# A change to a kernel

A Trainium2 kernel in Tile. Each change is traced through the code before it is run; then its result is given, and at the end why.

## The inputs

The reference program's inputs, by name, type and shape:

~~~text
x: float32 [4, 384, 32, 32]
L0_conv_x_proj_weight: float32 [4, 44, 384]
L0_conv_dt_projs_weight: float32 [4, 384, 12]
L0_conv_dt_projs_bias: float32 [4, 384]
L0_conv_A_logs: float32 [1536, 16]
L0_conv_Ds: float32 [1536]
L0_conv_ln_weight: float32 [384]
L0_conv_ln_bias: float32 [384]
L0_ffn_gate_w: float32 [384, 4]
L0_ffn_gate_b: float32 [4]
L0_ffn_w1: float32 [4, 384, 1536]
L0_ffn_b1: float32 [4, 1536]
L0_ffn_w2: float32 [4, 1536, 384]
L0_ffn_b2: float32 [4, 384]
L1_conv_w_qkv: float32 [512, 384]
L1_conv_w_out: float32 [384, 512]
L1_conv_b_out: float32 [384]
L1_ffn_c_fc_1: float32 [1536, 32]
L1_ffn_c_fc_2: float32 [1, 12]
L1_ffn_c_proj_1: float32 [32, 1536]
L1_ffn_c_proj_2: float32 [12, 1]
~~~

## The kernel

This version passes the check below. Parts that the changes do not touch are left out, as marked.

~~~python
from contextlib import ExitStack, nullcontext
import numpy as np
import concourse.bass as bass
import concourse.tile as tile
from concourse import mybir
from concourse.masks import make_identity
F32 = mybir.dt.float32
I32 = mybir.dt.int32
AF = mybir.ActivationFunctionType
ALU = mybir.AluOpType
AX = mybir.AxisListType
PSUM = bass.MemoryType.PSUM
DRAM = bass.MemoryType.DRAM
P = 128
B = 4
D = 384
DC = D // P
HW = 32
L = HW * HW
HF = 512
NH = L // HF
KG = 4
ORDER = (0, 1, 3, 2)
NS = 16
R = 12
XD = R + 2 * NS
XA = P // 2
XP = XA + XD
NE = 4
TOP = 2
HID = 1536
FC = HID // P
SLOT = 256
NROW = (TOP * L // P + NE - 1) * P
NFULL = TOP * L // SLOT
NHALF = (NROW - NFULL * SLOT) // P
NSLOT = NFULL + NHALF
HEADS = 8
HD = 64
LIMIT = 1e30
INNER = HEADS * HD
MB = L // P
DB = 32
NB = D // DB
NJ = P // DB
NG = NS // NJ
KR = 32
KJ = D // KR
_COLS = [
# ... lines 50 to 58 left out
COL = {}
# ... lines 60 to 63 left out
NCOL = _at
NARROW = {"kw": 8, "k12": 2, "k4": 5, "got": 1, "bb": 2}
WIDE = {"kw": 10, "k12": 3, "k4": 4, "got": 2, "bb": 2}
EXACT = {"kw": 4, "k12": 2, "k4": 4, "got": 2}
FORWARD = 20000
NARROW_BANKS = {"o": 1, "p": 3}
WIDE_BANKS = {"o": 2, "p": 6}
class Room:
    def __init__(self, tc, ctx, name, bufs):
        self.tc, self.name, self.bufs = tc, name, bufs
        self.sb = ctx.enter_context(tc.tile_pool(name=name, bufs=1, reuse_waits="tile"))
    def open_banks(self, ctx, banks):
        self.banks = banks
        self.ps = ctx.enter_context(
            self.tc.tile_pool(name=self.name + "_ps", bufs=1, space=PSUM, reuse_waits="tile")
        )
    def tile(self, shape, tag, name):
        return self.sb.tile(shape, F32, tag=tag, name=name, bufs=self.bufs.get(tag, 1))
    def bank(self, tag, name):
        return self.ps.tile([P, HF], F32, tag=tag, name=name, bufs=self.banks[tag])
def halves(i):
    return slice(i * HF, (i + 1) * HF)
class Body:
    def __init__(self, ctx, tc, a):
        self.tc, self.nc, self.a = tc, tc.nc, a
        nc = self.nc
        const = ctx.enter_context(tc.tile_pool(name="const", bufs=1))
        self.const = const
        nc.scalar.preload_act_table_set("natural_log_exp_and_others")
        self.cols = const.tile([P, NCOL], F32, tag="cols", name="cols")
        nc.scalar.dma_start(out=self.cols, in_=a["cols"])
        self.ident = const.tile([P, P], F32, tag="ident", name="ident")
        make_identity(nc, self.ident)
        self.ones = const.tile([P, P], F32, tag="ones", name="ones")
        nc.gpsimd.memset(self.ones, 1.0)
        self.eps5 = const.tile([P, 1], F32, tag="eps5", name="eps5")
        nc.gpsimd.memset(self.eps5, 1e-5)
        self.eps6 = const.tile([P, 1], F32, tag="eps6", name="eps6")
        nc.gpsimd.memset(self.eps6, 1e-6)
        self.minus1 = const.tile([P, 1], F32, tag="minus1", name="minus1")
        nc.gpsimd.memset(self.minus1, -1.0)
        self.c2mean = const.tile([P, 1], F32, tag="c2mean", name="c2mean")
# ... lines 106 to 108 left out
    def exp_again(self, ins):
        with self.tc.issue_after(ins), self.tc.high_priority():
            self.nc.scalar.preload_act_table_set("natural_log_exp_and_others")
    def inverse_root(self, out, var, eps, scale=1.0):
        self.nc.scalar.activation(out, var, AF.Ln, bias=eps, scale=scale)
        self.nc.scalar.activation(out, out, AF.Exp, scale=-0.5)
    def col(self, name, i):
        at = COL[name][0] + i
        return self.cols[:, at : at + 1]
    def layernorm(self, src, dst, eps, psum, work, parts=range(NH)):
        nc = self.nc
        for i in parts:
            sl = halves(i)
            mean = psum.tile([P, HF], F32, tag="ps", name="ln_mean")
# ... lines 123 to 129 left out
            for c in range(DC):
                sq = work.tile([P, HF], F32, tag="k2", name="ln_sq", bufs=6)
                nc.scalar.activation(sq, dst[:, c, sl], AF.Square)
                sqs.append(sq)
            var = psum.tile([P, HF], F32, tag="ps", name="ln_var")
# ... lines 135 to 139 left out
    def scan_layer(self, x1, between):
        nc, tc, a = self.nc, self.tc, self.a
        with ExitStack() as ctx:
            wp = ctx.enter_context(tc.tile_pool(name="s_w", bufs=1))
            work = ctx.enter_context(tc.tile_pool(name="s_work", bufs=1))
            dram = ctx.enter_context(tc.tile_pool(name="s_dram", bufs=3, space=DRAM))
            dap = ctx.enter_context(tc.tile_pool(name="s_da", bufs=2, space=PSUM))
            psum = ctx.enter_context(tc.tile_pool(name="s_ps", bufs=2, space=PSUM))
            wx = wp.tile([P, DC, KG // 2, XP], F32, tag="wx", name="wx")
            nc.scalar.dma_start(out=wx, in_=a["wx"].rearrange("(c p) k m -> p c k m", p=P))
            nega = wp.tile([P, KG * NB * NG], F32, tag="nega", name="nega")
# ... lines 151 to 153 left out
            dsum = wp.tile([P, DC], F32, tag="dsum", name="dsum")
# ... lines 155 to 158 left out
            sel = wp.tile([P, DB], F32, tag="sel", name="sel")
# ... lines 160 to 162 left out
            def start(b):
                x = work.tile([P, DC, L], F32, tag="u", name="u")
                src = a["x"][b].rearrange("(c p) l -> p c l", p=P)
                if b > 0:
                    nc.sync.dma_start(out=x, in_=src)
                    self.layernorm(x, x, self.eps6, psum, work)
                    return x
                for i in range(NH):
                    nc.sync.dma_start(out=x[:, :, halves(i)], in_=src[:, :, halves(i)])
                self.layernorm(x, x, self.eps6, psum, work, parts=[0])
                return x
            def finish(b, y, i):
                self.layernorm(y, y, self.eps5, psum, work, parts=[i])
                for c in range(DC):
# ... lines 177 to 181 left out
                    x = work.tile([P, HF], F32, tag="k2", name="x", bufs=6)
# ... lines 183 to 201 left out
            for n, unit in enumerate(units):
# ... lines 203 to 205 left out
                if n + 1 < len(units):
# ... lines 207 to 209 left out
                    project = self.project(units[n + 1], us[nb], wx, work, dram, psum, ahead)
                    next(project)
                if n % NH == 0:
                    carry = wp.tile([P, NB * NG], F32, tag=f"carry{n // NH % 2}", name="carry")
                if k == 0 and i == 0:
                    y = work.tile([P, DC, L], F32, tag="y", name="y")
                for c in range(DC):
                    acc = psum.tile([P, HF], F32, tag="ps", name="acc")
                    for _ in self.chunk(
                        unit, n % NH == 0, c, fed, carry, nega, sel, acc, work, dap
                    ):
                        next(project, None)
                    if k % 2 == 0:
                        ys = y[:, c, halves(i)]
                        out = acc
                    else:
                        w = slice(i * (HW // NH), (i + 1) * (HW // NH))
                        ys = y[:, c, :].rearrange("p (h w) -> p h w", h=HW)[:, :, w]
                        out = acc.rearrange("p (w h) -> p h w", h=HW)
                    if k == 0:
                        nc.vector.scalar_tensor_tensor(
                            ys, us[b][:, c, halves(i)], dsum[:, c : c + 1], out, op0=ALU.mult, op1=ALU.add
                        )
                    else:
                        nc.vector.tensor_add(ys, ys, out)
                if k == ORDER[-1]:
                    self.under_way.setdefault(b, fed[2])
                    finish(b, y, i)
                    if n + 1 == len(units) or units[n + 1][0] != b:
                        between(b)
    def project(self, unit, u, wx, work, dram, psum, made):
        nc, a = self.nc, self.a
# ... lines 242 to 244 left out
        def rows_of(c):
            if by_cols:
                return u[:, c, :].rearrange("p (h w) -> p h w", h=HW)[:, :, w]
            return u[:, c, halves(i)]
        def to_rows(ap):
            return ap.rearrange("p (w h) -> p h w", h=HW) if by_cols else ap
        def part(c):
            if by_cols:
                return u[:, c, :].rearrange("p (h w) -> p w h", h=HW)[:, w, :]
            return u[:, c, halves(i)]
        def split(ap):
            return ap.rearrange("p (w h) -> p w h", h=HW) if by_cols else ap
        def k2(name, shape=(P, HF)):
            return work.tile([*shape], F32, tag="k2", name=name, bufs=6)
# ... lines 259 to 261 left out
        if k < KG // 2:
            ps = psum.tile([P, HF], F32, tag="ps", name="xd_ps")
# ... lines 264 to 269 left out
            both = dram.tile([XP, HF], F32, tag=f"both{k}{i}", name="both")
            nc.sync.dma_start(out=both, in_=xd)
            self.kept[k, i] = both
        else:
            both = self.kept[k - KG // 2, i]
            nc.sync.dma_start(out=xd, in_=both)
        at = k // (KG // 2) * XA + R
# ... lines 277 to 279 left out
        for g in range(NG):
            bc = work.tile([P, 2, HF], F32, tag="bcs", name="bcs", bufs=5)
# ... lines 282 to 286 left out
        dd = dram.tile([2, D, HF], F32, tag="dd", name="dd")
        made += [bcs, dd]
        yield
        def begin(c):
            ps = psum.tile([P, HF], F32, tag="ps", name="dt_ps")
            nc.tensor.matmul(ps, wdt[:, c * P : (c + 1) * P], xd, start=True, stop=True)
            bias = self.col("dtb", k * DC + c)
            mag, one_e, lnw = k2("mag"), k2("one_e"), k2("lnw")
            relu = k2("relu") if b == 0 else ps
            nc.scalar.activation(mag, ps, AF.Abs, bias=bias)
            nc.scalar.activation(relu, ps, AF.Relu, bias=bias)
# ... lines 298 to 300 left out
            if b == 0:
                nc.scalar.activation(one_e, one_e, AF.Identity, bias=1.0, scale=-1.0)
                terms = [lnw, one_e, mag, relu]
                for t in terms:
                    nc.tensor.matmul(
                        ps, self.ident, t, start=(t is terms[0]), stop=(t is terms[-1])
                    )
            else:
                nc.scalar.activation(one_e, one_e, AF.Identity, bias=self.minus1)
            return ps, mag, one_e, lnw
        def behind(engine):
            if self.place_behind is None:
                return nullcontext()
            return self.tc.issue_after(self.place_behind[engine])
        for c in range(DC):
            ps, mag, one_e, lnw = begin(c)
            yield
            if b > 0:
                with behind("pool"):
                    nc.gpsimd.tensor_sub(mag, one_e, mag)
                    nc.gpsimd.tensor_sub(lnw, lnw, mag)
            yield
            d, du = mag, one_e
            rows = slice(c * P, (c + 1) * P)
            with behind("dve"):
                if b > 0:
                    nc.vector.tensor_add(ps, ps, lnw)
# ... lines 328 to 332 left out
    def chunk(self, unit, first, c, fed, carry, nega, sel, acc, work, dap):
# ... lines 334 to 337 left out
        for q in range(NJ // 2):
            pair = []
            at = c * P + q * 2 * DB
            for s in range(2):
                t = work.tile([P, 2, HF], F32, tag="dtr", name="dtr", bufs=7)
# ... lines 343 to 349 left out
        def run(ap):
            return ap[:, ::-1] if k >= 2 else ap
        last = 0 if k >= 2 else HF - 1
        for g in range(NG):
            bc = bcs[g]
            out = []
            for q in range(NJ // 2):
                bx = work.tile([P, 2, HF], F32, tag="bx", name="bx", bufs=6)
# ... lines 358 to 362 left out
                for j in range(2):
                    block = c * NJ + 2 * q + j
                    col = (k * NB + block) * NG + g
                    da = dap.tile([P, HF], F32, tag="da", name="da")
# ... lines 367 to 369 left out
                    hold = carry[:, at + j : at + j + 1]
                    h = bx[:, j, :] if q == 0 else da
                    nc.vector.tensor_tensor_scan(
                        run(h), run(da), run(bx[:, j, :]), 0.0 if first else hold,
                        ALU.mult, ALU.add,
                    )
                    if q == 1:
                        if first:
                            nc.vector.tensor_copy(hold, h[:, last : last + 1])
                        dve = nc.vector.tensor_mul(bx[:, j, :], h, cg).ins
                if q == 0:
                    if first:
                        for j in range(2):
                            nc.vector.tensor_copy(
# ... lines 384 to 396 left out
            self.place_behind = {"pool": pool, "dve": dve}
            yield
    def open_tail(self, ctx):
        nc, tc, a = self.nc, self.tc, self.a
        self.dram = ctx.enter_context(tc.tile_pool(name="t_dram", bufs=1, space=DRAM))
        self.x2 = [
            self.dram.tile([L, D], F32, tag=f"x2_{b}", name=f"x2_{b}") for b in range(B)
        ]
        self.sums = self.const.tile(
            [P, B, HEADS // 2, MB * 2, NH], F32, tag="sums", name="sums"
        )
        return Room(tc, ctx, "t", NARROW)
    def tail_batch(self, b, x1, room):
        if b == 0:
            self.moe_consts(room)
            self.route(b, x1, room)
        xc = self.first_layer(b, room)
        self.second_layer(b, xc, room, lambda: b + 2 < B and self.route(b + 1, x1, room))
    def first_layer(self, b, room):
        self.experts(b, self.slots, room)
        with self.tc.high_priority(offset=FORWARD):
            xt, xn = self.combine(b, *self.place, room)
            return self.prologue(xt, xn, room)
    def second_layer(self, b, xc, room, between):
        att = self.attention(xc, self.sums[:, b], room)
        between()
        with self.tc.high_priority(offset=FORWARD):
            self.last_layers(b, att, room)
    def overflow(self, room):
        nc = self.nc
        flag = self.const.tile([1, 1], I32, tag="flag", name="flag")
        top = room.tile([P, 1], "top", "top")
        nc.vector.tensor_reduce(
            top, self.sums.rearrange("p b t m i -> p (b t m i)"), AX.X, ALU.max
        )
        ps = room.bank("p", "top_ps")
        nc.tensor.matmul(ps[:1, :P], top, self.ident, start=True, stop=True)
        nc.vector.tensor_reduce(top[:1, :], ps[:1, :P], AX.X, ALU.max)
        nc.vector.tensor_scalar(flag, top[:1, :], LIMIT, None, op0=ALU.is_gt)
        return flag
    def tokens(self, b):
        return self.x2[b].rearrange("(m p) d -> p m d", p=P)
    def stats(self, xt, eps, room):
        nc = self.nc
        st = room.tile([P, MB, 6], "st", "st")
        mv = room.tile([P, MB, 2], "mv", "mv")
        rstd = room.tile([P, MB], "rstd", "rstd")
        for m in range(MB):
            nc.vector.bn_stats(st[:, m, :], xt[:, m, :])
            nc.vector.bn_aggr(mv[:, m, :], st[:, m, :])
        self.inverse_root(rstd, mv[:, :, 1], eps)
        return mv[:, :, 0], rstd
    def less_mean(self, mean, rstd, room, tag):
        less = room.tile([P, MB], tag, "less")
        ps = room.bank("p", "less_ps")[:, :MB]
        self.nc.scalar.copy(ps, rstd)
        self.nc.vector.scalar_tensor_tensor(less, mean, -1.0, ps, op0=ALU.mult, op1=ALU.mult)
        return less
    def moe_consts(self, room):
        nc, a, wp = self.nc, self.a, self.const
        turn = wp.tile([P, DC, P + NE], F32, tag="turn", name="turn")
        wg = turn[:, :, P:]
        nc.sync.dma_start(out=wg, in_=a["wg"].rearrange("(c p) e -> p c e", p=P))
        for c in range(DC):
            nc.vector.tensor_copy(turn[:, c, :P], self.ident)
        ps = room.bank("p", "wg_ps")
        for c in range(DC):
            nc.tensor.matmul(ps[:, :NE], self.ones, wg[:, c, :], start=(c == 0), stop=(c == DC - 1))
        for c in range(DC):
            nc.vector.scalar_tensor_tensor(
                wg[:, c, :], ps[:, :NE], -1.0 / D, wg[:, c, :], op0=ALU.mult, op1=ALU.add
            )
        self.turn = turn
        bg = wp.tile([P, NE], F32, tag="bg", name="bg")
        nc.sync.dma_start(out=bg, in_=a["bg"].partition_broadcast(P))
        self.bg = bg
        def count(name, shape, pattern, base=0, channel=0):
            i = wp.tile([P, *shape], I32, tag=name, name=name + "_i")
            nc.gpsimd.iota(i, pattern=pattern, base=base, channel_multiplier=channel)
            f = i.bitcast(F32)
            nc.vector.tensor_copy(f, i)
            return f
        before = count("before", [P], [[1, P]], channel=-1)
        nc.vector.tensor_scalar(before, before, 0.0, None, op0=ALU.is_gt)
        self.before = before
        lower = count("lower", [NE, NE], [[1, NE], [-1, NE]])
        nc.vector.tensor_scalar(lower, lower, 0.0, None, op0=ALU.is_gt)
        self.lower = lower
        self.full = count("full", [L // P], [[P, L // P]])
        self.slot_at = count("slot_at", [NSLOT], [[1, NSLOT]])
        size = NROW
        self.zero = wp.tile([P, P], F32, tag="zero", name="zero")
        nc.gpsimd.memset(self.zero, 0.0)
        self.rows, self.made = [], []
        for b in range(B):
            self.rows.append(self.dram.tile([size, D], F32, tag=f"rows{b}", name=f"rows{b}"))
            self.made.append(self.dram.tile([size, D], F32, tag=f"made{b}", name=f"made{b}"))
    def clear(self, b):
        nc = self.nc
        self.zeroed = []
        for at in range(0, NROW, P):
            ins = nc.sync.dma_start(
                out=self.rows[b][at : at + P, :].rearrange("p (c d) -> p c d", c=DC),
                in_=self.zero.unsqueeze(1).to_broadcast([P, DC, P]),
            ).ins
            self.depend(ins, self.under_way[b])
            self.zeroed.append(ins)
    def depend(self, later, earlier):
        self.tc.add_manual_dep(
            later, earlier.name,
            mybir.DependencyInfo(mybir.DependencyClass.Sync, mybir.DependencyReason.DATA),
            reason="order",
        )
    def route(self, b, x1, room):
        self.clear(b)
        with self.tc.high_priority(offset=FORWARD):
            self.place, self.slots = self.spread(b, x1, room)
    def spread(self, b, x1, room):
        nc = self.nc
        src = x1[b].rearrange("(c p) l -> p c l", p=P)
        st = room.tile([P, MB, 6], "r_st", "st")
        mv = room.tile([P, MB, 2], "r_mv", "mv")
        rstd = room.tile([P, MB], "r_rstd", "rstd")
        sc = room.tile([P, MB, NE], "sc", "sc")
        def evict(ps, xt, sc):
            ps = ps[:, :, : DC * (P + NE)].rearrange("p o (c e) -> p o c e", c=DC)
            nc.scalar.copy(xt.rearrange("p o (c e) -> p o c e", c=DC), ps[:, :, :, :P])
            nc.vector.tensor_reduce(
                sc, ps[:, :, :, P:].rearrange("p o c e -> p o e c"), AX.X, ALU.add
            )
        for m in [*range(MB // 2, MB, 2), *range(0, MB // 2, 2)]:
            x = room.tile([P, DC, 2 * P], "k4", "x")
            nc.sync.dma_start(out=x, in_=src[:, :, m * P : (m + 2) * P])
            xt = room.tile([P, 2, D], "k4", "xt")
            for o in range(2):
                ps = room.bank("p", "tt_ps")
                cols = slice(o * P, (o + 1) * P)
                for c in range(DC):
                    nc.tensor.matmul(
                        ps[:, c * (P + NE) : (c + 1) * (P + NE)], x[:, c, cols], self.turn[:, c, :],
                        start=True, stop=True,
                    )
                evict(ps.unsqueeze(1), xt[:, o : o + 1, :], sc[:, m + o : m + o + 1, :])
            for o in range(2):
                nc.vector.bn_stats(st[:, m + o, :], xt[:, o, :])
                nc.vector.bn_aggr(mv[:, m + o, :], st[:, m + o, :])
            nc.sync.dma_start(out=self.tokens(b)[:, m : m + 2, :], in_=xt)
        self.inverse_root(rstd, mv[:, :, 1], self.eps5)
        nc.vector.tensor_mul(sc, sc, rstd.unsqueeze(2).to_broadcast([P, MB, NE]))
        nc.vector.tensor_add(sc, sc, self.bg.unsqueeze(1).to_broadcast([P, MB, NE]))
        less = self.less_mean(mv[:, :, 0], rstd, room, "r_less")
        pos, gate, expert = self.places(sc, room)
        placed = []
        for m in range(MB):
            if m % 2 == 0:
                xt = room.tile([P, 2, D], "k4", "xt")
                nc.sync.dma_start(out=xt, in_=self.tokens(b)[:, m : m + 2, :])
            nc.scalar.activation(
                xt[:, m % 2, :], xt[:, m % 2, :], AF.Identity,
                bias=less[:, m : m + 1], scale=rstd[:, m : m + 1],
            )
            for k in range(TOP):
                put = nc.gpsimd.indirect_dma_start(
                    out=self.rows[b][:, :],
                    out_offset=bass.IndirectOffsetOnAxis(ap=pos[:, k, m : m + 1], axis=0),
                    in_=xt[:, m % 2, :], in_offset=None,
                ).ins
                for other in placed:
                    self.tc.declare_no_dep(put, other, reason="rows of different tokens")
                for other in self.zeroed:
                    self.depend(put, other)
                placed.append(put)
        return (pos, gate), (expert, placed)
    def places(self, sc, room):
        nc = self.nc
        nt = MB
        area = room.bank("o", "places")
        used_up = [0]
        def small(shape):
            lo = used_up[0]
            used_up[0] = lo + int(np.prod(shape[1:]))
            letters = "abcd"[: len(shape) - 1]
            return area[:, lo : used_up[0]].rearrange(
                f"p ({' '.join(letters)}) -> p {' '.join(letters)}",
                **dict(zip(letters, shape[1:])),
            )
        def over(v):
            return v.unsqueeze(2).to_broadcast([P, nt, NE])
# ... lines 585 to 595 left out
        above = room.tile(shape, "g_above", "g_above")
        same = small(shape)
        nc.vector.tensor_tensor(above, other, mine, op=ALU.is_gt)
        nc.vector.tensor_tensor(same, other, mine, op=ALU.is_equal)
        nc.vector.tensor_mul(same, same, self.lower.unsqueeze(1).to_broadcast(shape))
        nc.vector.tensor_add(above, above, same)
        rank = room.tile([P, nt, NE], "g_rank", "g_rank")
# ... lines 603 to 605 left out
        for k in range(TOP):
            nc.vector.tensor_scalar(chosen[:, k], number, float(k), None, op0=ALU.is_equal)
        nc.vector.tensor_scalar(rank, number, float(TOP), None, op0=ALU.is_lt)
        nc.vector.tensor_mul(prob, prob, rank)
        nc.vector.tensor_reduce(red, prob, AX.X, ALU.add)
        nc.vector.tensor_scalar_add(red, red, 1e-9)
        part = room.tile([P, nt], "g_red", "g_red")
        nc.vector.reciprocal(part, red)
        nc.vector.tensor_mul(sc, prob, over(part))
        ps = room.bank("p", "cnt_ps")
        n = nt * NE
        flat = rank.rearrange("p m e -> p (m e)")
# ... lines 618 to 621 left out
        run = room.tile([P, nt, NE], "g_run", "g_run")
# ... lines 623 to 628 left out
        need = room.tile([P, NE, ns], "g_need", "g_need")
# ... lines 630 to 634 left out
        blocks = room.tile([P, NE], "g_blocks", "g_blocks")
# ... lines 636 to 640 left out
        first = room.tile([P, 2, NE + 1], "g_first", "g_first")
        nc.vector.memset(first[:, :, :1], 0.0)
        for e in range(NE):
            nc.vector.tensor_add(first[:, :, e + 1], first[:, :, e], used[:, :, e])
        pairs, odd = first[:, 0], first[:, 1]
        more = room.tile([P, 1], "g_more", "g_more")
        nc.vector.tensor_scalar(more, pairs[:, NE:], float(NFULL), None, op0=ALU.is_gt)
        at = cnt[:, 0]
        nc.vector.tensor_add(at, at, run[:, :nt, :])
        full, back = room.tile([P, NE], "g_full", "g_full"), small([P, NE])
# ... lines 651 to 663 left out
        )
        nc.vector.tensor_scalar(full, used[:, 0], float(SLOT), None, op0=ALU.mult)
        ends = room.tile([P, nt, NE], "g_ends", "g_ends")
        nc.vector.tensor_tensor(
# ... lines 668 to 674 left out
        row = room.tile([P, nt, NE], "g_row", "g_row")
        nc.vector.tensor_add(row, at, ends)
        pick = room.tile([P, 2, TOP, nt, NE], "g_pick", "g_pick")
# ... lines 678 to 685 left out
        pos = room.sb.tile([P, TOP, nt], I32, tag="g_pos", name="g_pos", bufs=2)
        nc.vector.tensor_copy(pos, picked[:, 0])
        def later(n, before, name):
            flags = room.tile([P, n, NE - 1], "g_" + name, "g_" + name)
            nc.vector.tensor_tensor(
                flags, self.slot_at[:, :n].unsqueeze(2).to_broadcast([P, n, NE - 1]),
                before[:, 1:NE].unsqueeze(1).to_broadcast([P, n, NE - 1]), op=ALU.is_ge,
            )
            return flags
        ef = room.tile([P, NSLOT], "g_ef", "g_ef")
# ... lines 696 to 698 left out
        half = room.tile([P, 2, NHALF], "g_half", "g_half")
# ... lines 700 to 707 left out
        expert = room.sb.tile([P, NSLOT], I32, tag="g_expert", name="g_expert", bufs=2)
        nc.vector.tensor_copy(expert, ef)
        weight = room.tile([P, TOP, nt], "g_weight", "g_weight")
        nc.vector.tensor_copy(weight, picked[:, 1])
        return pos, weight, expert
    def experts(self, b, routed, room):
        nc, a = self.nc, self.a
        rows, made = self.rows[b], self.made[b]
        expert, placed = routed
        nw = 4
        wf = FC // nw
        def fetch(s):
            e = nc.values_load(
                expert[0:1, s : s + 1], engines=[mybir.EngineType.SP], min_val=0, max_val=NE - 1
            )
            one = bass.ds(e, 1)
            bb = room.tile([P, FC + D], "bb", "bb")
            nc.sync.dma_start(out=bb, in_=a["bb"][one].rearrange("e p x -> (e p) x"))
            w1, w2 = [], []
            for q in range(nw):
                w = room.tile([P, DC, wf * P], "kw", "w1")
# ... lines 729 to 734 left out
            for q in range(nw):
                w = room.tile([P, wf, D], "kw", "w2")
# ... lines 737 to 743 left out
        def extent(s):
            full = min(s, NFULL)
            return full * SLOT + (s - full) * P, SLOT if s < NFULL else P
        def gather(s):
            at, size = extent(s)
            xs = room.tile([P, size // P, D], "k4", "xs")
            got = nc.sync.dma_start(
                out=xs, in_=rows[at : at + size, :].rearrange("(t p) d -> p t d", p=P)
            ).ins
            for put in placed:
                self.depend(got, put)
            xc = room.tile([P, DC, size], "k4", "xc")
            for lo in range(0, DC, HF // size):
                ps = room.bank("p", "xc_ps").rearrange("p (r l) -> p r l", l=size)
                n = min(HF // size, DC - lo)
                for c in range(lo, lo + n):
                    for t in range(size // P):
# ... lines 761 to 763 left out
                        )
                nc.vector.tensor_copy(xc[:, lo : lo + n, :], ps[:, :n, :])
            return xc
        weights, xc = fetch(0), gather(0)
        for s in range(NSLOT):
            w1, w2, bb = weights
            at, size = extent(s)
            hs = room.tile([P, FC, size], "k12", "hs")
            n = HF // size
            for f in range(0, FC, n):
                ps = room.bank("p", "h_ps").rearrange("p (r l) -> p r l", l=size)
                for r in range(n):
                    for c in range(DC):
                        nc.tensor.matmul(
                            ps[:, r, :], w1[(f + r) // wf][:, c, (f + r) % wf * P : ((f + r) % wf + 1) * P],
                            xc[:, c, :], start=(c == 0), stop=(c == DC - 1),
                        )
                for r in range(n):
# ... lines 782 to 785 left out
            if s + 1 < NSLOT:
                weights, xc = fetch(s + 1), gather(s + 1)
            y = room.tile([P, size // P, D], "k4", "y")
            for t in range(size // P):
                out = room.bank("o", "y_ps")
                for f in range(FC):
                    nc.tensor.matmul(
# ... lines 793 to 795 left out
                nc.vector.tensor_add(y[:, t, :], out[:, :D], bb[:, FC:])
            queue = nc.sync if s + 1 < NSLOT else nc.scalar
            queue.dma_start(
                out=made[at : at + size, :].rearrange("(t p) d -> p t d", p=P), in_=y
            )
    def combine(self, b, pos, gate, room):
        nc = self.nc
        xt = room.tile([P, MB, D], "k12", "xt")
        nc.sync.dma_start(out=xt, in_=self.tokens(b))
        diag = []
        for k in range(TOP):
            d = room.tile([P, MB, P], "k4", "diag")
            nc.gpsimd.tensor_mul(
                d, self.ident.unsqueeze(1).to_broadcast([P, MB, P]),
                gate[:, k, :].unsqueeze(2).to_broadcast([P, MB, P]),
            )
            diag.append(d)
        got = []
        for m in range(MB):
            got.append(room.tile([P, TOP, D], "kw", "got"))
            for k in range(TOP):
                nc.gpsimd.indirect_dma_start(
                    out=got[m][:, k, :], out_offset=None, in_=self.made[b][:, :],
                    in_offset=bass.IndirectOffsetOnAxis(ap=pos[:, k, m : m + 1], axis=0),
                )
        for m in range(MB):
            ps = room.bank("p", "w_ps")[:, :D]
            for k in range(TOP):
                nc.tensor.matmul(
                    ps, diag[k][:, m, :], got[m][:, k, :], start=(k == 0), stop=(k == TOP - 1)
                )
            nc.vector.tensor_add(xt[:, m, :], xt[:, m, :], ps)
        nc.sync.dma_start(out=self.tokens(b), in_=xt)
        return xt, [got[m][:, 0, :] for m in range(MB)]
    def prologue(self, xt, xn, room):
        nc = self.nc
        mean, rstd = self.stats(xt, self.eps6, room)
        less = self.less_mean(mean, rstd, room, "less")
        for m in range(MB):
            nc.scalar.activation(
                xn[m], xt[:, m, :], AF.Identity, bias=less[:, m : m + 1], scale=rstd[:, m : m + 1]
            )
        xc = room.tile([P, DC, L], "k12", "xc")
        for i in range(NH):
            for c in range(DC):
                ps = room.bank("p", "tc_ps")
                for j in range(HF // P):
                    nc.tensor.transpose(
                        ps[:, j * P : (j + 1) * P], xn[i * (HF // P) + j][:, c * P : (c + 1) * P],
                        self.ident,
                    )
                nc.scalar.copy(xc[:, c, halves(i)], ps)
        return xc
    def attention(self, xc, sums, room):
        nc, a = self.nc, self.a
        def project(t):
            wq = room.tile([P, DC, P], "got", "wqkv")
            nc.sync.dma_start(
                out=wq, in_=a["wqkv"][:, t * P : (t + 1) * P].rearrange("(c p) e -> p c e", p=P)
            )
            w = room.tile([P, L], "kw", "w")
            for i in range(NH):
                ps = room.bank("p", "w_ps")
                for c in range(DC):
                    nc.tensor.matmul(
                        ps, wq[:, c, :], xc[:, c, halves(i)], start=(c == 0), stop=(c == DC - 1)
                    )
                nc.scalar.copy(w[:, halves(i)], ps)
            vt = room.tile([P, MB, P], "kw", "vt")
            for i in range(NH):
                ps = room.bank("p", "v_ps")
                for j in range(HF // P):
                    m = i * (HF // P) + j
                    nc.tensor.transpose(
                        ps[:, j * P : (j + 1) * P], w[:, m * P : (m + 1) * P], self.ident
                    )
                nc.scalar.copy(
                    vt[:, i * (HF // P) : (i + 1) * (HF // P), :].rearrange("p m e -> p (m e)"), ps
                )
            return w, vt
        def scores(t, w, i, j, before):
            ex = room.tile([P, 2, HF], "k4", "ex")
            banks, done = [room.bank("p", "s_ps") for _ in range(2)], []
            for o, ps in enumerate(banks):
                rows = slice(o * HD, (o + 1) * HD)
                ins = nc.tensor.matmul(
                    ps, w[rows, j * P : (j + 1) * P], w[rows, halves(i)], start=True, stop=True
                ).ins
                if o == 0 and before is not None:
                    self.depend(ins, before)
            for o, ps in enumerate(banks):
                done.append(nc.scalar.activation(
                    ex[:, o, :], ps, AF.Exp, scale=HD**-0.5,
                    accum_out=sums[:, t, 2 * j + o, i : i + 1],
                ).ins)
            return ex, done
        def divide(t, att):
            inv = room.tile([P, 2 * MB], "inv", "inv")
            nc.vector.tensor_reduce(inv, sums[:, t], AX.X, ALU.add)
            nc.vector.reciprocal(inv, inv)
            for i in range(NH):
                ps = room.bank("p", "bc_ps")
                for j in range(HF // P):
                    m = i * (HF // P) + j
                    for o in range(2):
                        at = 2 * m + o
                        nc.tensor.matmul(
                            ps[o * HD : (o + 1) * HD, j * P : (j + 1) * P],
                            inv[:, at : at + 1].to_broadcast([P, HD]), self.ident,
                            start=True, stop=True,
                        )
                nc.vector.tensor_mul(att[:, halves(i)], att[:, halves(i)], ps)
        steps = [(t, i, j) for t in range(HEADS // 2) for i in range(NH) for j in range(MB)]
        made = [project(0)]
        ahead = scores(0, made[0][0], 0, 0, None)
        atts = []
        for n, (t, i, j) in enumerate(steps):
            ex, (early, last) = ahead
            if i == 0 and j == 0:
                atts.append(room.tile([P, L], "kw", "att"))
                if t + 1 < HEADS // 2:
                    made.append(project(t + 1))
            if n + 1 < len(steps):
                t2, i2, j2 = steps[n + 1]
                ahead = scores(t2, made[t2][0], i2, j2, early)
            if j == 0:
                out = room.bank("o", "o_acc")
            for o in range(2):
                cols = slice(o * HD, (o + 1) * HD)
                ins = nc.tensor.matmul(
                    out[cols, :], made[t][1][:, j, cols], ex[:, o, :],
                    start=(j == 0), stop=(j == MB - 1),
                ).ins
                if o == 0:
                    self.depend(ins, last)
            if j == MB - 1:
                nc.scalar.copy(atts[t][:, halves(i)], out)
                if i == NH - 1:
                    divide(t, atts[t])
        return atts
    def last_layers(self, b, att, room):
        nc, a = self.nc, self.a
        nq = P // KR
        nt = INNER // P
        wa = room.tile([P, nt - 1, D], "kw", "wa")
        nc.sync.dma_start(out=wa, in_=a["wa"].rearrange("p (t d) -> p t d", d=D))
        wb = room.tile([P, 2, D], "kw", "wb")
        nc.sync.dma_start(out=wb, in_=a["wb"].rearrange("p (t d) -> p t d", d=D))
        wc = room.tile([P, 3, D], "kw", "wc")
        nc.sync.dma_start(out=wc, in_=a["wc"].rearrange("p (t d) -> p t d", d=D))
        wz = wb[:, 1, :]
        nc.vector.tensor_scalar(wz, wz, self.c2mean, None, op0=ALU.subtract)
        fc1 = wc[:, 0, :].rearrange("p (q m) -> p q m", m=P)
        pj1 = wc[:, 1, :].rearrange("p (f r) -> p f r", r=KR)
# ... lines 950 to 955 left out
        x2 = room.tile([P, DC, L], "k12", "x2")
        zs = []
        for i in range(NH):
            part = []
            for m in range(i * (HF // P), (i + 1) * (HF // P), 2):
                part.append(room.tile([P, 2, D], "k4", "xt"))
                nc.sync.dma_start(out=part[-1], in_=self.tokens(b)[:, m : m + 2, :])
            for c in range(DC):
                ps = room.bank("p", "o_ps")
                chunk = slice(c * P, (c + 1) * P)
                for t in range(nt):
                    w = wa[:, t, chunk] if t < nt - 1 else wb[:, 0, chunk]
                    nc.tensor.matmul(ps, w, att[t][:, halves(i)], start=(t == 0), stop=False)
                for j in range(HF // P):
                    nc.tensor.matmul(
# ... lines 971 to 975 left out
                )
            mean = room.bank("p", "x2_mean")
            for c in range(DC):
                nc.tensor.matmul(
                    mean, self.ones, x2[:, c, halves(i)], start=(c == 0), stop=(c == DC - 1)
                )
            sq = room.tile([P, DC, HF], "k12", "x2_sq")
            for c in range(DC):
# ... lines 984 to 986 left out
                nc.scalar.activation(sq[:, c, :], sq[:, c, :], AF.Square)
            zp = room.bank("p", "z_ps")
            for c in range(DC):
                nc.tensor.matmul(
                    zp, wz[:, c * P : (c + 1) * P], x2[:, c, halves(i)],
                    start=(c == 0), stop=(c == DC - 1),
                )
            var = room.bank("p", "x2_var")
            for c in range(DC):
                nc.tensor.matmul(var, self.ones, sq[:, c, :], start=(c == 0), stop=(c == DC - 1))
            z = room.tile([P, HF], "k4", "z")
            self.inverse_root(z, var, self.eps5, scale=1.0 / D)
            nc.vector.tensor_mul(z, z, zp)
            zs.append(z)
        ng = 6
        def hidden(i, at):
            hs = room.tile([P, ng, HF], "k12", "hs")
            early = None
            for f in range(at, at + ng, 2):
                banks = [room.bank("p", "h_ps") for _ in range(2)]
                for o, ps in enumerate(banks):
                    rows = slice((f + o) % nq * KR, ((f + o) % nq + 1) * KR)
                    ins = nc.tensor.matmul(
                        ps, fc1[rows, (f + o) // nq, :], zs[i][rows, :], start=True, stop=True
                    ).ins
                    if o == 0 and early is not None:
                        self.depend(ins, early)
                done = [
                    nc.scalar.copy(hs[:, f - at + o, :], ps).ins for o, ps in enumerate(banks)
                ]
                early = done[0]
            self.exp_again(nc.scalar.activation(hs, hs, AF.Gelu).ins)
            return hs
        for i in range(NH):
            out = room.bank("o", "f_acc")
            for at in range(0, FC, ng):
                hs = hidden(i, at)
                for f in range(at, at + ng):
                    nc.tensor.matmul(
                        out[f % nq * KR : (f % nq + 1) * KR, :], pj1[:, f, :], hs[:, f - at, :],
                        start=(f < nq), stop=(f >= FC - nq),
                    )
            y = room.tile([P, HF], "k4", "fy")
            nc.vector.tensor_copy(y, out)
            for c in range(DC):
                ps = room.bank("p", "fo_ps")
                nc.tensor.matmul(ps, pj2[:, c * P : (c + 1) * P], y, start=True, stop=True)
                o = room.tile([P, HF], "k4", "out")
                nc.vector.tensor_add(o, ps, x2[:, c, halves(i)])
                nc.sync.dma_start(out=a["out"][b][c * P : (c + 1) * P, halves(i)], in_=o)
    def second_layer_exact(self):
        nc, tc, a = self.nc, self.tc, self.a
        with ExitStack() as ctx:
            wp = ctx.enter_context(tc.tile_pool(name="e_w", bufs=1))
            work = ctx.enter_context(tc.tile_pool(name="e_work", bufs=2))
            self.wqkv = wp.tile([P, DC, INNER], F32, tag="wqkv", name="wqkv")
            nc.sync.dma_start(out=self.wqkv, in_=a["wqkv"].rearrange("(c p) e -> p c e", p=P))
            vt = wp.tile([P, MB, HEADS // 2, 2, P], F32, tag="vt", name="vt")
# ... lines 1045 to 1047 left out
            for b in range(B):
                xc = work.tile([P, DC, L], F32, tag="xc", name="xc", bufs=1)
                att = work.tile([P, HEADS // 2, L], F32, tag="att", name="att", bufs=1)
                with ExitStack() as part:
                    room = Room(tc, part, f"e{b}", EXACT)
                    room.open_banks(part, NARROW_BANKS)
                    xt = room.tile([P, MB, D], "k12", "xt")
                    nc.sync.dma_start(out=xt, in_=self.tokens(b))
                    xn = [xt[:, m, :] for m in range(MB)]
                    nc.vector.tensor_copy(xc, self.prologue(xt, xn, room))
                with ExitStack() as part:
                    psum = part.enter_context(tc.tile_pool(name=f"e{b}_a", bufs=2, space=PSUM))
                    self.attention_exact(xc, att, work, psum)
                with ExitStack() as part:
                    room = Room(tc, part, f"e{b}_", EXACT)
                    room.open_banks(part, NARROW_BANKS)
                    self.last_layers(b, [att[:, t, :] for t in range(HEADS // 2)], room)
    def attention_exact(self, xn, att, work, psum):
        nc, wqkv, vt = self.nc, self.wqkv, self.vt
        for m in range(MB):
            ps = psum.tile([P, HEADS // 2, 2, HD], F32, tag="p", name="v_ps")
# ... lines 1069 to 1075 left out
        def project(t):
            wk = [work.tile([HD + 1, L], F32, tag="wk", name="wk", bufs=3) for _ in range(2)]
            wq = [work.tile([HD + 1, L], F32, tag="wq", name="wq", bufs=3) for _ in range(2)]
            for o in range(2):
                nc.gpsimd.memset(wk[o][HD:, :], 1.0)
            for i in range(NH):
                ps = psum.tile([P, HF], F32, tag="p", name="w_ps")
                for c in range(DC):
                    nc.tensor.matmul(
                        ps, wqkv[:, c, t * P : (t + 1) * P], xn[:, c, halves(i)],
                        start=(c == 0), stop=(c == DC - 1),
                    )
                for o in range(2):
                    rows = ps[o * HD : (o + 1) * HD, :]
                    nc.vector.tensor_copy(wk[o][:HD, halves(i)], rows)
                    nc.scalar.mul(wq[o][:HD, halves(i)], rows, HD**-0.5)
            return list(zip(wk, wq))
        def maxima(wk, wq):
            neg = work.tile([P, MB], F32, tag="neg", name="neg")
            for j in range(MB):
                ps = psum.tile([P, L], F32, tag="s", name="max_ps")
# ... lines 1097 to 1102 left out
            for i in range(NH):
                ps = psum.tile([P, HF], F32, tag="p", name="row_ps")
# ... lines 1105 to 1111 left out
        def weigh(h, wk, wq):
            out = psum.tile([P, L], F32, tag="o", name="o_acc", bufs=1)
            def weights(j):
                ps = psum.tile([P, L], F32, tag="s", name="s_ps")
                for i in range(NH):
                    nc.tensor.matmul(
                        ps[:, halves(i)], wk[:, j * P : (j + 1) * P], wq[:, halves(i)],
                        start=True, stop=True,
                    )
                ex = work.tile([P, L], F32, tag="k4", name="ex", bufs=8)
                nc.scalar.activation(ex, ps, AF.Exp)
                return ex
            ahead = weights(0)
            for j in range(MB):
# ... lines 1126 to 1128 left out
                for i in range(NH):
# ... lines 1130 to 1132 left out
                    )
            own = slice(0, HD) if h % 2 == 0 else slice(HD, P)
            sums = slice(HD, P) if h % 2 == 0 else slice(0, HD)
            inv = work.tile([P, L], F32, tag="inv", name="inv", bufs=1)
            nc.vector.reciprocal(inv[own, :], out[sums, :])
            nc.vector.tensor_mul(att[own, h // 2, :], out[own, :], inv[own, :])
        pending = None
        for t in range(HEADS // 2):
            for o, (wk, wq) in enumerate(project(t)):
                maxima(wk, wq)
                if pending is not None:
                    weigh(*pending)
                pending = (2 * t + o, wk, wq)
        weigh(*pending)
def build(nc, a):
    with tile.TileContext(nc, schedule_with_timeline_sim=True) as tc, ExitStack() as ctx:
        body = Body(ctx, tc, a)
        dram = ctx.enter_context(tc.tile_pool(name="x1", bufs=1, space=DRAM))
        x1 = [dram.tile([D, L], F32, tag=f"x1_{b}", name=f"x1_{b}") for b in range(B)]
        with ExitStack() as tail:
            room = body.open_tail(tail)
            def between(b):
                if b > 0:
                    body.tail_batch(b - 1, x1, room)
            with ExitStack() as banks:
                room.open_banks(banks, NARROW_BANKS)
                body.scan_layer(x1, between)
                wide = Room(tc, tail, "w", WIDE)
                wide.open_banks(banks, NARROW_BANKS)
                body.route(B - 1, x1, wide)
                xc = body.first_layer(B - 1, wide)
            with ExitStack() as banks:
                wide.open_banks(banks, WIDE_BANKS)
                body.second_layer(B - 1, xc, wide, lambda: None)
                flag = body.overflow(wide)
        over = nc.values_load(flag[0:1, 0:1], min_val=0, max_val=1)
        with tc.If(over > 0):
            body.second_layer_exact()
def layouts(inputs):
    i = {k: np.asarray(v) for k, v in inputs.items()}
    def vec(v, lead):
        return np.moveaxis(v.reshape(*lead, P, -1), len(lead), 0).reshape(P, -1)
    packed = {
        "alog": np.ascontiguousarray(
# ... lines 1177 to 1196 left out
        at = k // (KG // 2) * XA
        wx[:, k % (KG // 2), at : at + XD] = i["L0_conv_x_proj_weight"][k].T
        wdt[k, at : at + R] = i["L0_conv_dt_projs_weight"][k].T
    arrays = {
# ... lines 1201 to 1208 left out
        "bb": np.concatenate(
            [
                i["L0_ffn_b1"].reshape(NE, FC, P).transpose(0, 2, 1),
                np.broadcast_to(i["L0_ffn_b2"][:, None, :], (NE, P, D)),
            ],
            axis=2,
# ... lines 1215 to 1217 left out
        "wb": np.concatenate(
            [wout[-1], np.tile(wz, (1, nq)).reshape(DC, P, P).transpose(1, 0, 2).reshape(P, -1)],
            axis=1,
        ),
        "wc": np.concatenate(
            [
                fc1.reshape(KR, FC // nq, nq, P).transpose(2, 0, 1, 3).reshape(P, -1),
                i["L1_ffn_c_proj_1"].T.reshape(FC, P, KR).transpose(1, 0, 2).reshape(P, -1),
                np.tile(eye.T, (nq, 1)),
# ... lines 1227 to 1231 left out
def kernel(**inputs):
# ... lines 1233 to 1236 left out
    a = {
        k: nc.dram_tensor(f"in_{k}", v.shape, mybir.dt.from_np(v.dtype), kind="ExternalInput").ap()
        for k, v in arrays.items()
    }
    a["out"] = nc.dram_tensor("out_0", (B, D, L), F32, kind="ExternalOutput").ap()
# ... lines 1242 to 1245 left out
~~~

## The check

Each version is built for the chip and then run in the instruction-level simulator with its race detector on. The run must end, and the outputs must be finite and agree with the reference within bounds. A version can fail by a data race, a semaphore race, a deadlock, NaN or inf, wrong values, a read of memory that it has not written, or a refusal by the build. The simulator fills memory that was never written with NaN and refuses most reads of bytes that still belong to an earlier tile. Tile gives a tile its slot at its first write; tiles of one tag take their slots in the order in which the code first writes them, while other ready work may be reordered; a deadlock over slots is found when the kernel is built.

## Change 1, to the kernel above

~~~diff
--- before.py
+++ after.py
@@ -409,19 +409,22 @@
     def tail_batch(self, b, x1, room):
         if b == 0:
             self.moe_consts(room)
-            self.route(b, x1, room)
+            for step in self.route(b, x1, room):
+                step()
         xc = self.first_layer(b, room)
-        self.second_layer(b, xc, room, lambda: b + 2 < B and self.route(b + 1, x1, room))
+        self.second_layer(b, xc, room, self.route(b + 1, x1, room))
     def first_layer(self, b, room):
         self.experts(b, self.slots, room)
         with self.tc.high_priority(offset=FORWARD):
             xt, xn = self.combine(b, *self.place, room)
             return self.prologue(xt, xn, room)
     def second_layer(self, b, xc, room, between):
-        att = self.attention(xc, self.sums[:, b], room)
-        between()
+        first, second = between
+        att = self.attention(xc, self.sums[:, b], room, first if b == 1 else None)
+        if b == 1:
+            second()
         with self.tc.high_priority(offset=FORWARD):
-            self.last_layers(b, att, room)
+            self.last_layers(b, att, room, between if b == 0 else ())
     def overflow(self, room):
         nc = self.nc
         flag = self.const.tile([1, 1], I32, tag="flag", name="flag")
@@ -508,9 +511,17 @@
             reason="order",
         )
     def route(self, b, x1, room):
-        self.clear(b)
-        with self.tc.high_priority(offset=FORWARD):
-            self.place, self.slots = self.spread(b, x1, room)
+        def forward():
+            return nullcontext() if b == 1 else self.tc.high_priority(offset=FORWARD)
+        parts = self.spread(b, x1, room)
+        def first():
+            self.clear(b)
+            with forward():
+                next(parts)
+        def second():
+            with forward():
+                self.place, self.slots = next(parts)
+        return first, second
     def spread(self, b, x1, room):
         nc = self.nc
         src = x1[b].rearrange("(c p) l -> p c l", p=P)
@@ -541,6 +552,7 @@
                 nc.vector.bn_stats(st[:, m + o, :], xt[:, o, :])
                 nc.vector.bn_aggr(mv[:, m + o, :], st[:, m + o, :])
             nc.sync.dma_start(out=self.tokens(b)[:, m : m + 2, :], in_=xt)
+        yield
         self.inverse_root(rstd, mv[:, :, 1], self.eps5)
         nc.vector.tensor_mul(sc, sc, rstd.unsqueeze(2).to_broadcast([P, MB, NE]))
         nc.vector.tensor_add(sc, sc, self.bg.unsqueeze(1).to_broadcast([P, MB, NE]))
@@ -566,7 +578,7 @@
                 for other in self.zeroed:
                     self.depend(put, other)
                 placed.append(put)
-        return (pos, gate), (expert, placed)
+        yield (pos, gate), (expert, placed)
     def places(self, sc, room):
         nc = self.nc
         nt = MB
@@ -846,7 +858,7 @@
                     )
                 nc.scalar.copy(xc[:, c, halves(i)], ps)
         return xc
-    def attention(self, xc, sums, room):
+    def attention(self, xc, sums, room, between=None):
         nc, a = self.nc, self.a
         def project(t):
             wq = room.tile([P, DC, P], "got", "wqkv")
@@ -928,12 +940,14 @@
                 ).ins
                 if o == 0:
                     self.depend(ins, last)
+            if between is not None and n == len(steps) - MB:
+                between()
             if j == MB - 1:
                 nc.scalar.copy(atts[t][:, halves(i)], out)
                 if i == NH - 1:
                     divide(t, atts[t])
         return atts
-    def last_layers(self, b, att, room):
+    def last_layers(self, b, att, room, between=()):
         nc, a = self.nc, self.a
         nq = P // KR
         nt = INNER // P
@@ -998,6 +1012,8 @@
             self.inverse_root(z, var, self.eps5, scale=1.0 / D)
             nc.vector.tensor_mul(z, z, zp)
             zs.append(z)
+        for step in between:
+            step()
         ng = 6
         def hidden(i, at):
             hs = room.tile([P, ng, HF], "k12", "hs")
@@ -1018,7 +1034,7 @@
             self.exp_again(nc.scalar.activation(hs, hs, AF.Gelu).ins)
             return hs
         for i in range(NH):
-            out = room.bank("o", "f_acc")
+            out = room.bank("p" if between and i == 0 else "o", "f_acc")
             for at in range(0, FC, ng):
                 hs = hidden(i, at)
                 for f in range(at, at + ng):
@@ -1159,11 +1175,12 @@
                 body.scan_layer(x1, between)
                 wide = Room(tc, tail, "w", WIDE)
                 wide.open_banks(banks, NARROW_BANKS)
-                body.route(B - 1, x1, wide)
+                for step in body.route(B - 1, x1, wide):
+                    step()
                 xc = body.first_layer(B - 1, wide)
             with ExitStack() as banks:
                 wide.open_banks(banks, WIDE_BANKS)
-                body.second_layer(B - 1, xc, wide, lambda: None)
+                body.second_layer(B - 1, xc, wide, (None, None))
                 flag = body.overflow(wide)
         over = nc.values_load(flag[0:1, 0:1], min_val=0, max_val=1)
         with tc.If(over > 0):
~~~

### Trace

1. The hunks in order:
 - `tail_batch`: `route` now returns two steps. Batch 0 runs both at once, and `second_layer` receives a pair instead of a lambda.
 - `second_layer`: for b == 1 the first step goes into `attention` and the second runs after it. For b == 0 both go into `last_layers`.
 - `route`: a closure pair `first`/`second` over the generator `parts`, with no `high_priority` of its own for b == 1.
 - `spread`: a `yield` after the transpose loop and a final `yield` in place of `return`. Tags up to the first `yield`: k4, p, r_st, r_mv, r_rstd, sc.
 - `attention`: calls `between` at `n == len(steps) - MB`.
 - `last_layers`: runs the steps after `zs`. `f_acc` moves from tag "o" to tag "p" for i == 0 when steps were given.
 - `build`: runs both steps for batch 3, then passes `(None, None)`.

2. Does the Python run for every b?
 - `tail_batch(0)`: `for step in self.route(0, ...)` runs `first` (`clear`, then `next(parts)` to the bare yield), then `second`, whose `next(parts)` receives `((pos, gate), (expert, placed))`. That unpacks into `self.place, self.slots`.
 - `tail_batch(1)` makes the pair for batch 2.
 - `tail_batch(2)` makes the pair for batch 3. Only b == 1 and b == 0 call steps, so that generator never starts and emits nothing. This matches the old `b + 2 < B` being false.
 - Batch 3 unpacks `(None, None)`, then `attention` gets None and `last_layers` gets `()`.
 - `area` and the other names inside `places` do not move.
 Nothing raises here.

3. Are `self.place`, `self.slots` and `self.zeroed` those of the right batch?
 - Batch 0's `combine(b, *self.place, room)` is emitted in `first_layer(0)`, before the steps of route(1) run in `last_layers(0)`. Experts(1) comes later and reads route(1)'s slots.
 - Route(2)'s `second` runs after `attention(1)`, thus after `combine(1)`. Experts(2) follows it.
 - `self.zeroed` of route(2) is set in `first` at n = 56, and the puts in `second` read it. No other `clear` lies between.
 - Batch 3's route in `build` overwrites only after `tail_batch(2)` has emitted its layers.
 Order holds for all four.

4. Does `self.under_way[b]` exist when `clear` runs? `tail_batch(0)` is called from `between(1)`, after `self.under_way.setdefault(b, fed[2])` for b = 1. `tail_batch(1)` comes from `between(2)`. Both keys exist, and both instructions precede the clears in the code, so the manual edges point backwards in time.

5. `attention` for b = 1: the loop has 4 · 2 · 8 = 64 steps, so n = 56 is (t, i, j) = (3, 1, 0).
 - By then `ahead = scores(...)` for step 57 has been emitted, `out` holds the one "o" bank, and AV matmul 56 is emitted. Then `first` runs.
 - Does `first` need "o"? Up to the bare `yield`, `spread` takes only `room.bank("p", "tt_ps")`. `places` with `area = room.bank("o", "places")` lies after it, in `second`. At that point `nc.scalar.copy(atts[t][:, halves(i)], out)` for j == 7 has been emitted, so the "o" slot will be released.
 The split point closes this one.

6. Slots during that insertion.
 - k4 has 5 in NARROW. ex56 and ex57 are live at most, so 3 remain for `x` and `xt`. First trip m = 4: x, xt; middle m = 6; last m = 2. Each x dies after its six matmuls, and each xt after `bn_stats` and the DMA to tokens.
 - p has 3. The two banks of step 57 are drained by their Exp instructions. tt_ps takes one at a time and is freed by `evict`.
 - Can the manual edges close a ring? Scores(58) waits for `early` of 57. AV 57 waits for `last` of 57. Neither Exp of 57 waits for anything in `spread`. Scores(58) takes its banks after the tt_ps banks; those wait for `x` from `x1[2]`, which the scan of batch 2 emitted earlier, from its own pools.
 The graph runs one way.

7. `last_layers` for b = 0: after the `zs` loop the live k4 tiles are z0 and z1, leaving 3.
 - `spread` needs x and xt (2), later one `xt` per two m. `zs` is read by `hidden`, emitted after, and no `spread` instruction waits for it.
 - On p nothing is live: `mean`, `zp` and `var` have had their last readers emitted (lines 984 to 986 are left out; `nc.vector.tensor_mul(z, z, zp)` is printed).
 - On "o", attention's last copies are emitted, so `places` gets the bank.
 The steps can all finish.

8. `f_acc` on p for i == 0 is the suspicious place: 3 banks, one held across the whole FC loop.
 - `room.bank` precedes `hidden`, but the slot comes at the first write. That write follows `hidden(0, 0)`, which writes six banks in three pairs.
 - f_acc then takes one slot. `hidden(0, 6)` writes pairs with the remaining two. Does one pair fit? Two matmuls, two copies, then both free for the next pair; `self.depend(ins, early)` needs only the first copy of the previous pair.
 - Would a strict rotation of slots hang instead? With 3 slots in rotation, the third bank after f_acc would land on f_acc. The passing code decides this for "kw" with 8 slots: the `att` tiles stay live into `last_layers` while w and vt tiles keep coming. The sequence w0 vt0, w1 vt1, att0, w2 vt2, att1, w3 vt3 and so on would hit a live att in rotation. Slots therefore come from the free ones, so two free banks suffice.
 - Afterwards `nc.vector.tensor_copy(y, out)` releases f_acc and `fo_ps` takes p banks.
 - Trips at = 0, 6: then i = 1 uses "o", which waits only for `places` to be done.
 No ring.

9. Accumulation in the moved bank: `start=(f < nq)` opens each of the four quadrants at f = 0..3, then f = 4..11 add. The Trainium skill's PSUM page says a first matmul clears bits for its bank and the quadrants it writes, so quadrants stay independent. The tile has the same `[P, HF]` shape, a whole bank, and hidden's matmuls sit in other banks. Same values.

10. k12 at that point: x2 and one hs, 2 slots; `spread` uses no k12. hs for at = 6 waits for f_acc matmuls 0..5, which need the p slot of step 8, available. Closed.

11. Activation tables: `inverse_root` in `second` now sits before Gelu in code, and the scheduler may move it among the Gelus. The Trainium skill's ScalarE page says a compiler pass puts a load before every activation that needs one. That affects time, not values.

12. DRAM: route(1) writes `x2_1` and `rows1` while batch 0 reads `x2_0`; route(2) writes `x2_2` and `rows2` during attention of batch 1. Separate tags, separate tiles. Every put keeps `self.depend(put, other)` on all clears, and `gather` keeps `self.depend(got, put)`. `g_weight` has one slot; `combine` of the previous batch, its reader, is emitted before the next `second` writes it. No unordered pair.

13. Forecast: no fault is found. The riskiest new access is `f_acc` in the three-bank p tag; it is closed by `banks = [room.bank("p", "h_ps") for _ in range(2)]`, which needs only the two banks left. The left-out lines of `places` may hold more p banks, but no other p bank is live there. The version should pass.

Verdict before the run: it passes the check (chance of passing: 86 in 100).

### Result

The version passed the check.

## Why change 1 passed

A near version deadlocked:

~~~text
DeadlockException: Deadlock detected!
Tile wqkv_22509 (needed by I-22510, InstDMACopy from kernel.py::852) is waiting for a slot of tag 'got' of pool 't' (bufs=1); all of that tag's slots are held by wqkv_22475.
Tile wc_17125 (needed by I-17126, InstDMACopy from kernel.py::946) is waiting for a slot of tag 'kw' of pool 't' (bufs=8); all of that tag's slots are held by att_16100, att_16298, att_16496, att_16694, vt_16510, w_16499, wa_17121, wb_17123.
Tile places_16890 (needed by I-16891, InstTensorReduce from kernel.py::585) is waiting for a slot of tag 'o' of pool 't_ps' (bufs=1); all of that tag's slots are held by o_acc_16776.
[cut]
~~~

From that version to this one (the hunks that bear on the fault; 6 others are left out):

~~~diff
--- before.py
+++ after.py
@@ -419,7 +420,10 @@
             return self.prologue(xt, xn, room)
     def second_layer(self, b, xc, room, between):
-        att = self.attention(xc, self.sums[:, b], room, between if b == 1 else None)
+        first, second = between
+        att = self.attention(xc, self.sums[:, b], room, first if b == 1 else None)
+        if b == 1:
+            second()
         with self.tc.high_priority(offset=FORWARD):
-            self.last_layers(b, att, room, between if b == 0 else None)
+            self.last_layers(b, att, room, between if b == 0 else ())
     def overflow(self, room):
         nc = self.nc
@@ -508,7 +512,15 @@
         )
     def route(self, b, x1, room):
-        self.clear(b)
-        with self.tc.high_priority(offset=FORWARD):
-            self.place, self.slots = self.spread(b, x1, room)
+        def forward():
+            return nullcontext() if b == 1 else self.tc.high_priority(offset=FORWARD)
+        parts = self.spread(b, x1, room)
+        def first():
+            self.clear(b)
+            with forward():
+                next(parts)
+        def second():
+            with forward():
+                self.place, self.slots = next(parts)
+        return first, second
     def spread(self, b, x1, room):
         nc = self.nc
@@ -541,4 +553,5 @@
                 nc.vector.bn_aggr(mv[:, m + o, :], st[:, m + o, :])
             nc.sync.dma_start(out=self.tokens(b)[:, m : m + 2, :], in_=xt)
+        yield
         self.inverse_root(rstd, mv[:, :, 1], self.eps5)
         nc.vector.tensor_mul(sc, sc, rstd.unsqueeze(2).to_broadcast([P, MB, NE]))
~~~

The delicate place is `attention` for b == 1. At n = 56 of 64 steps, j is 0, so tag "o", one bank in `NARROW_BANKS`, holds an accumulator with seven more j to come. `area = room.bank("o", "places")` needs that bank. The bare `yield` in `spread`, with `first if b == 1 else None` and `second()` after `attention`, lets only the transpose half run inside; of the tags that `attention` also uses, that half takes k4 and p only. `places` is then written after `nc.scalar.copy(atts[t][:, halves(i)], out)`.

The near version passed the whole `between` at b == 1. Its message says `places_16890` waits for tag 'o', held by `o_acc_16776`. The ring likely closes through code order: the score banks of step 58 come after `cnt_ps` in tag p, and `cnt_ps` waits for `places`. The four `xt` tiles of the scatter loop keep their k4 slots until their puts have `pos`, but k4 has five slots, so that tag alone need not close it. The message is cut, so that half is not shown. The waits of `wc_17125` and `wqkv_22509` are likely later work held up behind it.

The rule comes from the section on the check: one tag's tiles are first written in code order, and a slot cycle is found at build.

The trace in hindsight. The forecast was right. Step 5 decided it: it placed n = 56 at (3, 1, 0), saw the single "o" bank held, and found `places` after the bare `yield`. Step 8's claim that slots come from the free ones is an inference; the message fits it, since `wa` and `wb` hold kw slots beside four live `att` tiles. The pass settles its doubt about `f_acc` holding one of three p banks, and step 13's doubt about left-out lines of `places`. Step 7 rests partly on left-out lines of `last_layers`. Step 11, on table loads, cites a skill page; the chip was not run.

To carry over. When a call is moved into a loop that holds an accumulator bank, list every tag the called code takes, and check that a one-slot tag held across the loop is not among them before its release is emitted.
